# Feature evacuation moved from VectorE to ScalarE, with one semaphore for all embedding moves and a new early/late split

A Trainium2 kernel in raw Bass, reviewed for correctness before it was run.

## The reference

~~~python
import numpy as np
import jax
import jax.numpy as jnp
def _softmax(x, axis=-1):
    return jax.nn.softmax(x, axis=axis)
def _gelu(x):
    return jax.nn.gelu(x, approximate=True)
def _silu(x):
    return jax.nn.silu(x)
def _sigmoid(x):
    return jax.nn.sigmoid(x)
def _layernorm(x, axis=-1, eps=1e-05):
    m = jnp.mean(x, axis=axis, keepdims=True)
    v = jnp.var(x, axis=axis, keepdims=True)
    return (x - m) / jnp.sqrt(v + eps)
def _scatter_add(tgt, idx, src, axis=0):
    return tgt.at[idx].add(src)
def _segment_sum(src, seg, n):
    return jax.ops.segment_sum(src, seg, n)
kernel_name = 'mk_dlrm_tower_d1_rec_r8_aaba21'
def setup_inputs(seed: int=0):
    np.random.seed(seed)
    _w = jnp.asarray
    def _rec_inputs():
        import jax
        import jax.numpy as jnp
        _tk = jax.random.key(seed)
        ids = jnp.stack([jax.random.randint(jax.random.fold_in(_tk, 200 + f), (2048,), 0, v, jnp.int32) for f, v in enumerate([125000, 1000, 1250, 1250, 12500, 1250, 12500, 1000, 12500, 12500, 1000, 12500, 1250, 12500, 12500, 12500, 1250, 1000, 1250, 1250, 1000, 1250, 1000, 1250, 1250, 1250])], axis=1)
        tbl_0 = 0.05 * jax.random.normal(jax.random.fold_in(_tk, 500 + 0), (125000, 128), jnp.float32)
        tbl_1 = 0.05 * jax.random.normal(jax.random.fold_in(_tk, 500 + 1), (1000, 128), jnp.float32)
        tbl_2 = 0.05 * jax.random.normal(jax.random.fold_in(_tk, 500 + 2), (1250, 128), jnp.float32)
        tbl_3 = 0.05 * jax.random.normal(jax.random.fold_in(_tk, 500 + 3), (1250, 128), jnp.float32)
        tbl_4 = 0.05 * jax.random.normal(jax.random.fold_in(_tk, 500 + 4), (12500, 128), jnp.float32)
        tbl_5 = 0.05 * jax.random.normal(jax.random.fold_in(_tk, 500 + 5), (1250, 128), jnp.float32)
        tbl_6 = 0.05 * jax.random.normal(jax.random.fold_in(_tk, 500 + 6), (12500, 128), jnp.float32)
        tbl_7 = 0.05 * jax.random.normal(jax.random.fold_in(_tk, 500 + 7), (1000, 128), jnp.float32)
        tbl_8 = 0.05 * jax.random.normal(jax.random.fold_in(_tk, 500 + 8), (12500, 128), jnp.float32)
        tbl_9 = 0.05 * jax.random.normal(jax.random.fold_in(_tk, 500 + 9), (12500, 128), jnp.float32)
        tbl_10 = 0.05 * jax.random.normal(jax.random.fold_in(_tk, 500 + 10), (1000, 128), jnp.float32)
        tbl_11 = 0.05 * jax.random.normal(jax.random.fold_in(_tk, 500 + 11), (12500, 128), jnp.float32)
        tbl_12 = 0.05 * jax.random.normal(jax.random.fold_in(_tk, 500 + 12), (1250, 128), jnp.float32)
        tbl_13 = 0.05 * jax.random.normal(jax.random.fold_in(_tk, 500 + 13), (12500, 128), jnp.float32)
        tbl_14 = 0.05 * jax.random.normal(jax.random.fold_in(_tk, 500 + 14), (12500, 128), jnp.float32)
        tbl_15 = 0.05 * jax.random.normal(jax.random.fold_in(_tk, 500 + 15), (12500, 128), jnp.float32)
        tbl_16 = 0.05 * jax.random.normal(jax.random.fold_in(_tk, 500 + 16), (1250, 128), jnp.float32)
        tbl_17 = 0.05 * jax.random.normal(jax.random.fold_in(_tk, 500 + 17), (1000, 128), jnp.float32)
        tbl_18 = 0.05 * jax.random.normal(jax.random.fold_in(_tk, 500 + 18), (1250, 128), jnp.float32)
        tbl_19 = 0.05 * jax.random.normal(jax.random.fold_in(_tk, 500 + 19), (1250, 128), jnp.float32)
        tbl_20 = 0.05 * jax.random.normal(jax.random.fold_in(_tk, 500 + 20), (1000, 128), jnp.float32)
        tbl_21 = 0.05 * jax.random.normal(jax.random.fold_in(_tk, 500 + 21), (1250, 128), jnp.float32)
        tbl_22 = 0.05 * jax.random.normal(jax.random.fold_in(_tk, 500 + 22), (1000, 128), jnp.float32)
        tbl_23 = 0.05 * jax.random.normal(jax.random.fold_in(_tk, 500 + 23), (1250, 128), jnp.float32)
        tbl_24 = 0.05 * jax.random.normal(jax.random.fold_in(_tk, 500 + 24), (1250, 128), jnp.float32)
        tbl_25 = 0.05 * jax.random.normal(jax.random.fold_in(_tk, 500 + 25), (1250, 128), jnp.float32)
        _rk = jax.random.fold_in(_tk, 7)
        r_dense_features = -0.000520686 + 1.00062 * jax.random.normal(jax.random.fold_in(_rk, 101), (2048, 128), jnp.float32)
        W_top1 = 0.0405887 * jax.random.normal(jax.random.fold_in(_tk, 801), (607, 512), jnp.float32)
        W_top2 = 0.0441942 * jax.random.normal(jax.random.fold_in(_tk, 802), (512, 256), jnp.float32)
        W_top3 = 0.0625 * jax.random.normal(jax.random.fold_in(_tk, 803), (256, 1), jnp.float32)
        b_top1 = jnp.zeros((512,), jnp.float32)
        b_top2 = jnp.zeros((256,), jnp.float32)
        return (r_dense_features, ids, tbl_0, tbl_1, tbl_2, tbl_3, tbl_4, tbl_5, tbl_6, tbl_7, tbl_8, tbl_9, tbl_10, tbl_11, tbl_12, tbl_13, tbl_14, tbl_15, tbl_16, tbl_17, tbl_18, tbl_19, tbl_20, tbl_21, tbl_22, tbl_23, tbl_24, tbl_25, W_top1, b_top1, W_top2, b_top2, W_top3)
    r_dense_features, ids, tbl_0, tbl_1, tbl_2, tbl_3, tbl_4, tbl_5, tbl_6, tbl_7, tbl_8, tbl_9, tbl_10, tbl_11, tbl_12, tbl_13, tbl_14, tbl_15, tbl_16, tbl_17, tbl_18, tbl_19, tbl_20, tbl_21, tbl_22, tbl_23, tbl_24, tbl_25, W_top1, b_top1, W_top2, b_top2, W_top3 = _rec_inputs()
    def _L0_rec_setup():
        import jax, jax.numpy as jnp
        import numpy as np
        B, F, D = (2048, 26, 128)
        key = jax.random.key(seed)
        k1, k2 = jax.random.split(key)
        dense_features = jax.random.normal(k1, (B, D), dtype=jnp.float32)
        sparse_values = jax.random.normal(k2, (B, F, D), dtype=jnp.float32)
        return {'dense_features': dense_features, 'sparse_values': sparse_values}
    _L0_rec_all = _L0_rec_setup()
    _L0_rec_in = {k: v for k, v in _L0_rec_all.items() if k in ()}
    del _L0_rec_all
    return {'r_dense_features': r_dense_features, 'ids': ids, 'tbl_0': tbl_0, 'tbl_1': tbl_1, 'tbl_2': tbl_2, 'tbl_3': tbl_3, 'tbl_4': tbl_4, 'tbl_5': tbl_5, 'tbl_6': tbl_6, 'tbl_7': tbl_7, 'tbl_8': tbl_8, 'tbl_9': tbl_9, 'tbl_10': tbl_10, 'tbl_11': tbl_11, 'tbl_12': tbl_12, 'tbl_13': tbl_13, 'tbl_14': tbl_14, 'tbl_15': tbl_15, 'tbl_16': tbl_16, 'tbl_17': tbl_17, 'tbl_18': tbl_18, 'tbl_19': tbl_19, 'tbl_20': tbl_20, 'tbl_21': tbl_21, 'tbl_22': tbl_22, 'tbl_23': tbl_23, 'tbl_24': tbl_24, 'tbl_25': tbl_25, 'W_top1': W_top1, 'b_top1': b_top1, 'W_top2': W_top2, 'b_top2': b_top2, 'W_top3': W_top3}
def reference(r_dense_features, ids, tbl_0, tbl_1, tbl_2, tbl_3, tbl_4, tbl_5, tbl_6, tbl_7, tbl_8, tbl_9, tbl_10, tbl_11, tbl_12, tbl_13, tbl_14, tbl_15, tbl_16, tbl_17, tbl_18, tbl_19, tbl_20, tbl_21, tbl_22, tbl_23, tbl_24, tbl_25, W_top1, b_top1, W_top2, b_top2, W_top3):
    import jax
    import jax.numpy as jnp
    def _L0_rec_ref(dense_features, sparse_values):
        import jax, jax.numpy as jnp
        import numpy as np
        B, F, D = (2048, 26, 128)
        sd = jnp.einsum('bfd,bd->bf', sparse_values, dense_features)
        ss = jnp.einsum('bfd,bgd->bfg', sparse_values, sparse_values)
        iu, ju = jnp.triu_indices(F, k=1)
        pairs = ss[:, iu, ju]
        return jnp.concatenate([dense_features, sd, pairs], axis=1)
    e = jnp.stack([tbl_0[ids[:, 0]], tbl_1[ids[:, 1]], tbl_2[ids[:, 2]], tbl_3[ids[:, 3]], tbl_4[ids[:, 4]], tbl_5[ids[:, 5]], tbl_6[ids[:, 6]], tbl_7[ids[:, 7]], tbl_8[ids[:, 8]], tbl_9[ids[:, 9]], tbl_10[ids[:, 10]], tbl_11[ids[:, 11]], tbl_12[ids[:, 12]], tbl_13[ids[:, 13]], tbl_14[ids[:, 14]], tbl_15[ids[:, 15]], tbl_16[ids[:, 16]], tbl_17[ids[:, 17]], tbl_18[ids[:, 18]], tbl_19[ids[:, 19]], tbl_20[ids[:, 20]], tbl_21[ids[:, 21]], tbl_22[ids[:, 22]], tbl_23[ids[:, 23]], tbl_24[ids[:, 24]], tbl_25[ids[:, 25]]], axis=1)
    z = _L0_rec_ref(r_dense_features, e)
    z = z.reshape(z.shape[0], -1)
    h = jnp.concatenate([z, r_dense_features], axis=1)
    h = jnp.maximum(h @ W_top1 + b_top1, 0.0)
    h = jnp.maximum(h @ W_top2 + b_top2, 0.0)
    y = h @ W_top3
    return y
_drawn_inputs = setup_inputs
def setup_inputs(seed=0):
    import zlib
    import numpy as np
    out = dict(_drawn_inputs(seed))
    spreads = {'b_top1': (0.0, 0.1), 'b_top2': (0.0, 0.1)}
    factors = {}
    for name, (base, spread) in spreads.items():
        noise = np.random.default_rng([zlib.crc32(name.encode()), seed]).standard_normal(out[name].shape)
        drawn = base * np.exp(spread * noise) if base else spread * noise
        out[name] = jnp.asarray(drawn.astype(out[name].dtype))
    for name, factor in factors.items():
        out[name] = (out[name] * factor).astype(out[name].dtype)
    return out
~~~

## The kernel before

This version passed the check below.

~~~python
from contextlib import ExitStack
import numpy as np
import concourse.bass as bass
from concourse import mybir
F32 = mybir.dt.float32
F32R = mybir.dt.float32r
F16 = mybir.dt.float16
I32 = mybir.dt.int32
ALU = mybir.AluOpType
ACT = mybir.ActivationFunctionType
BATCH = 2048
D = 128
NF = 26
VOCAB = [125000, 1000, 1250, 1250, 12500, 1250, 12500, 1000, 12500, 12500, 1000, 12500, 1250,
         12500, 12500, 12500, 1250, 1000, 1250, 1250, 1000, 1250, 1000, 1250, 1250, 1250]
PICKED = [f for f in range(NF) if VOCAB[f] == min(VOCAB)]
NP = len(PICKED)
CH = 8
KR = min(VOCAB) // CH
GATHERED = [f for f in range(NF) if f not in PICKED]
NV = NF + 1
VECTORS = [NF] + GATHERED + PICKED
NR = 1 + len(GATHERED)
SLOT = 32
P = 128
TILES = BATCH // P
PAIRS_OF_TILES = TILES // 2
H1, H2 = 512, 256
M1, M2 = H1 // P, H2 // P
SHIFTS = NV // 2
NPAIR = NV * SHIFTS
KT = 3
ROWS = NV // KT
KP = ROWS * SHIFTS
WIDE = NV + SHIFTS
GROUP = 4
NG = (NR + GROUP - 1) // GROUP
GROUPS = [list(range(g * GROUP, min(g * GROUP + GROUP, NR))) for g in range(NG)]
GATHERS = [sum(s > 0 for s in slots) for slots in GROUPS]
LOOKS = NP // 2
TBANKS = 3
PASSAGE = ([x for k in range(LOOKS) for x in (("look", 0, k), ("turn", 0, k))]
           + [("turn", 0, g) for g in range(LOOKS, NG)] + [("turn", 1, g) for g in range(NG)])
BY_DVE = []
MOVER = [n not in BY_DVE for n in range(len(PASSAGE))]
assert len(PASSAGE) % TBANKS == 0
EARLY = [[0, 1, 2, 3], [9, 10, 11]]
LATE = [[4, 5, 6, 7, 8], [12, 13, 14]]
SPREAD_AT = {3: 0, 8: 1, 10: 2}
GRAM_BANKS = 2
QUADS = 4
PER_QUAD = P // QUADS
PER_BANK = PER_QUAD // GRAM_BANKS
def pair_rows():
    rows = []
    for i in range(NV):
        for t in range(1, SHIFTS + 1):
            a, b = sorted((VECTORS[i], VECTORS[(i + t) % NV]))
            if b == NF:
                rows.append(D + a)
            else:
                rows.append(D + NF + a * NF - a * (a + 1) // 2 + b - a - 1)
    return rows
def build(nc, dense, ids, ids_picked, tables, w1_pairs, w1_dense, b1, w2, b2, w3, out):
    with ExitStack() as ctx:
        def sb(name, shape, dt=F32):
            return ctx.enter_context(nc.sbuf_tensor(name, shape, dt))
        def sem(name):
            return ctx.enter_context(nc.semaphore(name))
        ident = sb("ident", [P, P])
        w1p = sb("w1p", [KP, KT, H1])
        w1d = sb("w1d", [D, 2, H1])
        w1x = sb("w1x", [D, H1])
        w2s = sb("w2s", [P, M1, H2])
        w3s = sb("w3s", [P, M2])
        b1s = sb("b1s", [P, M1])
        b2s = sb("b2s", [P, M2])
        idx = [sb(f"idx{q}", [P, NF], I32) for q in range(2)]
        rows = [sb(f"rows{q}", [P, NR, D]) for q in range(2)]
        emb = [sb(f"emb{q}", [D, P, SLOT]) for q in range(2)]
        xT = [sb(f"xT{q}", [D, P]) for q in range(2)]
        raw = [sb(f"raw{j}", [KR, CH, D]) for j in range(2)]
        high = [sb(f"high{f}", [KR, CH, D], F32R) for f in range(NP)]
        low = [sb(f"low{f}", [KR, CH, D], F32R) for f in range(NP)]
        row_i = sb("row_i", [KR, CH], I32)
        row_f = sb("row_f", [KR, CH])
        ids_int = sb("ids_int", [P, PAIRS_OF_TILES * 2 * NP], I32)
        ids_col = sb("ids_col", [P, 2, NP], F16)
        ident_h = sb("ident_h", [P, P], F16)
        hot = [sb(f"hot{f}", [KR, CH, 2 * P], F32R) for f in range(NP)]
        gram = sb("gram", [P, SLOT, WIDE])
        packed = sb("packed", [P, NPAIR])
        feat = sb("feat", [KP, KT, P])
        h1 = sb("h1", [P, M1, P])
        h2 = sb("h2", [P, M2, P])
        y_sb = sb("y_sb", [1, P])
        psT = [ctx.enter_context(nc.psum_tensor(f"psT{b}", [P, GROUP, P], F32)) for b in range(TBANKS)]
        psG = ctx.enter_context(nc.psum_tensor("psG", [P, GRAM_BANKS, 512], F32))
        psI = ctx.enter_context(nc.psum_tensor("psI", [P, 2, 2 * P], F32))
        psH1 = ctx.enter_context(nc.psum_tensor("psH1", [P, M1, P], F32))
        psF = ctx.enter_context(nc.psum_tensor("psF", [P, 4, P], F32))
        psH2 = psF
        psY = psF[0:1, KT, :]
        consts_loaded = sem("consts_loaded")
        picks_loaded = sem("picks_loaded")
        ident_zeroed = sem("ident_zeroed")
        ident_ready = sem("ident_ready")
        pads_zeroed = sem("pads_zeroed")
        w1x_ready = sem("w1x_ready")
        ids_loaded = [sem(f"ids_loaded{q}") for q in range(2)]
        dense_loaded = [sem(f"dense_loaded{q}") for q in range(2)]
        gathered = [[sem(f"gathered{q}_{g}") for g in range(NG)] for q in range(2)]
        raw_loaded = [sem(f"raw_loaded{j}") for j in range(2)]
        high_ready = sem("high_ready")
        low_ready = sem("low_ready")
        ident_h_ready = sem("ident_h_ready")
        rows_numbered = sem("rows_numbered")
        row_f_ready = sem("row_f_ready")
        ids_col_ready = sem("ids_col_ready")
        ids_spread = sem("ids_spread")
        hot_ready = sem("hot_ready")
        looked_up = sem("looked_up")
        transposed = sem("transposed")
        emb_by_act = sem("emb_by_act")
        emb_by_dve = sem("emb_by_dve")
        gram_done = sem("gram_done")
        gram_turned = sem("gram_turned")
        packed_ready = sem("packed_ready")
        feat_turned = sem("feat_turned")
        feat_ready = sem("feat_ready")
        l1_done = sem("l1_done")
        h1_ready = sem("h1_ready")
        l2_done = sem("l2_done")
        h2_ready = sem("h2_ready")
        l3_done = sem("l3_done")
        y_copied = sem("y_copied")
        y_stored = sem("y_stored")
        N_CONSTS = 6
        def moved(pair, n):
            ours = [m for m in range(len(PASSAGE)) if MOVER[m] == MOVER[n]]
            return (emb_by_act if MOVER[n] else emb_by_dve), len(ours) * pair + (ours.index(n) + 1)
        def bank_free(pair, n):
            return moved(pair, n - TBANKS) if n >= TBANKS else moved(pair - 1, n - TBANKS + len(PASSAGE))
        def before(pair, q):
            return (pair, 0) if q else (pair - 1, 1)
        block = ctx.enter_context(nc.Block())
        @block.sync
        def _(sp):
            def load(pair, q, fresh):
                if not fresh:
                    sp.wait_ge(transposed, 2 * NG * pair + (NG * q - NG))
                at = bass.ds((2 * pair + q) * P, P)
                sp.dma_start(idx[q][:, :], ids[at, :]).then_inc(ids_loaded[q], 16)
                sp.dma_start(rows[q][:, 0, :], dense[at, :]).then_inc(dense_loaded[q], 16)
            load(0, 0, True)
            load(0, 1, True)
            sp.dma_start(ids_int[:, :], ids_picked).then_inc(picks_loaded, 16)
            for k, f in enumerate(PICKED):
                if k >= 2:
                    sp.wait_ge(low_ready, k - 1)
                sp.dma_start(raw[k % 2][:, :, :], tables[f].rearrange("(p c) d -> p c d", c=CH)).then_inc(raw_loaded[k % 2], 16)
            with sp.Fori(1, PAIRS_OF_TILES) as pair:
                load(pair, 0, False)
                load(pair, 1, False)
        @block.gpsimd
        def _(pool):
            nc.gpsimd.memset(ident[:, :], 0.0).then_inc(ident_zeroed, 1)
            pool.wait_ge(ident_zeroed, 1)
            nc.gpsimd.affine_select(out=ident[:, :], in_=ident[:, :], compare_op=ALU.not_equal, fill=1.0,
                                    base=0, pattern=[[-1, P]], channel_multiplier=1).then_inc(ident_ready, 1)
            nc.gpsimd.iota(row_i[:, :], pattern=[[1, CH]], base=0, channel_multiplier=CH).then_inc(rows_numbered, 1)
            freed = pool.alloc_register("freed")
            def gather(pair, q, fresh):
                pool.wait_ge(ids_loaded[q], 16 * pair + 16)
                for g, slots in enumerate(GROUPS):
                    if not fresh:
                        pool.wait_ge(transposed, freed)
                        pool.reg_add(freed, freed, 1)
                    for s in slots:
                        if s > 0:
                            f = VECTORS[s]
                            pool.indirect_dma_start(
                                out=rows[q][:, s, :], out_offset=None, in_=tables[f],
                                in_offset=bass.IndirectOffsetOnAxis(ap=idx[q][:, f:f + 1], axis=0),
                            ).then_inc(gathered[q][g], 16)
            gather(0, 0, True)
            gather(0, 1, True)
            pool.reg_mov(freed, 1)
            with pool.Fori(1, PAIRS_OF_TILES) as pair:
                gather(pair, 0, False)
                gather(pair, 1, False)
        def emb_free(eng, pair, q):
            eng.wait_ge(gram_done, 2 * pair + (q - 1))
        def move(eng, copy, pair, q, n, fresh):
            kind, _, g = PASSAGE[n]
            bank = psT[n % TBANKS]
            if kind == "look":
                eng.wait_ge(looked_up, LOOKS * pair + (g + 1))
                if not fresh:
                    emb_free(eng, pair, 1)
                slots = slice(NR + 2 * g, NR + 2 * g + 2)
                for t in range(2):
                    last = copy(emb[t][:, :, slots], bank[:, :, :].rearrange(
                        "d (s t) b -> d t b s", t=2)[:, t, :, :])
                return last
            eng.wait_ge(transposed, 2 * NG * pair + (NG * q + g + 1))
            if not fresh:
                emb_free(eng, pair, q)
            slots = GROUPS[g]
            last = copy(emb[q][:, :, slots[0]:slots[-1] + 1],
                        bank[:, 0:len(slots), :].rearrange("d s b -> d b s"))
            if g == 0:
                if not fresh:
                    eng.wait_ge(l1_done, 2 * pair + (q - 1))
                last = copy(xT[q][:, :], bank[:, 0, :])
            return last
        @block.scalar
        def _(act):
            act.dma_start(w1p[:, :, :], w1_pairs).then_inc(consts_loaded, 16)
            act.dma_start(w1d[:, :, :], w1_dense).then_inc(consts_loaded, 16)
            act.dma_start(b1s[:, :], b1).then_inc(consts_loaded, 16)
            act.dma_start(w2s[:, :, :], w2).then_inc(consts_loaded, 16)
            act.dma_start(b2s[:, :], b2).then_inc(consts_loaded, 16)
            act.dma_start(w3s[:, :], w3).then_inc(consts_loaded, 16)
            def fill(pair, q, fresh):
                for n, x in enumerate(PASSAGE):
                    if x[1] == q and MOVER[n]:
                        move(act, nc.scalar.copy, pair, q, n, fresh).then_inc(emb_by_act, 1)
            def head(pair, q, fresh):
                act.wait_ge(l1_done, 2 * pair + (q + 1))
                act.wait_ge(l2_done, 2 * pair + q)
                for m in range(M1):
                    nc.scalar.activation(h1[:, m, :], psH1[:, m, :], ACT.Relu,
                                         bias=b1s[:, m:m + 1]).then_inc(h1_ready, 1)
                act.wait_ge(l2_done, 2 * pair + (q + 1))
                act.wait_ge(l3_done, 2 * pair + q)
                for m in range(M2):
                    nc.scalar.activation(h2[:, m, :], psH2[:, m, :], ACT.Relu,
                                         bias=b2s[:, m:m + 1]).then_inc(h2_ready, 1)
                act.wait_ge(l3_done, 2 * pair + (q + 1))
                if not fresh:
                    act.wait_ge(y_stored, 32 * pair + 16 * q)
                nc.scalar.copy(y_sb[:, :], psY).then_inc(y_copied, 1)
                act.wait_ge(y_copied, 2 * pair + (q + 1))
                act.dma_start(out[:, bass.ds((2 * pair + q) * P, P)], y_sb[:, :]).then_inc(y_stored, 16)
            for k in range(NP):
                act.wait_ge(raw_loaded[k % 2], 16 * (k // 2 + 1))
                nc.scalar.copy(high[k][:, :, :], raw[k % 2][:, :, :]).then_inc(high_ready, 1)
            fill(0, 0, True)
            act.wait_ge(consts_loaded, 16 * N_CONSTS)
            fill(0, 1, True)
            head(0, 0, True)
            with act.Fori(1, PAIRS_OF_TILES) as pair:
                fill(pair, 0, False)
                head(pair - 1, 1, False)
                fill(pair, 1, False)
                head(pair, 0, False)
            head(PAIRS_OF_TILES - 1, 1, False)
            act.wait_ge(y_stored, 16 * TILES)
        @block.vector
        def _(dve):
            def take_ids(pair, fresh):
                if not fresh:
                    dve.wait_ge(ids_spread, LOOKS * pair)
                nc.vector.tensor_copy(ids_col[:, :, :].rearrange("p t k -> p (t k)"),
                                      ids_int[:, bass.ds(2 * NP * pair, 2 * NP)]).then_inc(ids_col_ready, 1)
            def mark(pair, g, fresh):
                dve.wait_ge(ids_spread, LOOKS * pair + (g + 1))
                if not fresh:
                    dve.wait_ge(looked_up, LOOKS * pair + (g + 1 - LOOKS))
                for k in (2 * g, 2 * g + 1):
                    nc.vector.tensor_tensor(
                        hot[k][:, :, :], psI[0:KR, k % 2, :].unsqueeze(1).broadcast_to([KR, CH, 2 * P]),
                        row_f[:, :].unsqueeze(2).broadcast_to([KR, CH, 2 * P]), ALU.is_equal,
                    ).then_inc(hot_ready, 1)
            def take_features(pair, q):
                dve.wait_ge(feat_turned, 2 * pair + (q + 1))
                dve.wait_ge(l1_done, 2 * pair + q)
                nc.vector.tensor_copy(feat[:, :, :], psF[0:KP, 0:KT, :]).then_inc(feat_ready, 1)
            def turn_gram(pair, q):
                dve.wait_ge(gram_done, 2 * pair + (q + 1))
                dve.wait_ge(packed_ready, 2 * pair + q)
                for lo, n in ((0, NV), (NV, SHIFTS)):
                    src = psG[:, :, 0:PER_BANK * NV].rearrange("p k (g j) -> p j k g", j=NV)[:, 0:n, :, :]
                    dst = gram[:, :, lo:lo + n].rearrange("p i j -> p j i")
                    nc.vector.transpose(dst, src).then_inc(gram_turned, 1)
                dve.wait_ge(gram_turned, 4 * pair + (2 * q + 2))
                dve.wait_ge(feat_turned, 2 * pair + q)
                src = gram[:, :, :].rearrange("p i j -> p (i j)")[:, 1:NV * (WIDE + 1) + 1]
                src = src.rearrange("p (i j) -> p i j", j=WIDE + 1)[:, :, 0:SHIFTS]
                dst = packed[:, :].rearrange("p (i t) -> p i t", t=SHIFTS)
                nc.vector.tensor_copy(dst, src).then_inc(packed_ready, 1)
            for q in range(2):
                nc.vector.memset(emb[q][:, :, NV:SLOT], 0.0).then_inc(pads_zeroed, 1)
            dve.wait_ge(ident_ready, 1)
            nc.vector.tensor_copy(ident_h[:, :], ident[:, :]).then_inc(ident_h_ready, 1)
            dve.wait_ge(rows_numbered, 1)
            nc.vector.tensor_copy(row_f[:, :], row_i[:, :]).then_inc(row_f_ready, 1)
            dve.wait_ge(row_f_ready, 1)
            dve.wait_ge(picks_loaded, 16)
            take_ids(0, True)
            for k in range(NP):
                if k % 2 == 0:
                    mark(0, k // 2, True)
                dve.wait_ge(high_ready, k + 1)
                nc.vector.tensor_tensor(low[k][:, :, :], raw[k % 2][:, :, :], high[k][:, :, :].bitcast(F32),
                                        ALU.subtract).then_inc(low_ready, 1)
            dve.wait_ge(consts_loaded, 16 * N_CONSTS)
            nc.vector.tensor_tensor(w1x[:, :], w1d[:, 0, :], w1d[:, 1, :], ALU.add).then_inc(w1x_ready, 1)
            def prepare(pair, n, fresh, more):
                if more and n == 0:
                    take_ids(pair + 1, False)
                if more and n in SPREAD_AT:
                    mark(pair + 1, SPREAD_AT[n], False)
                if n in BY_DVE:
                    move(dve, nc.vector.tensor_copy, pair, PASSAGE[n][1], n, fresh).then_inc(emb_by_dve, 1)
            def step(pair, q, fresh, more):
                for n in EARLY[q]:
                    prepare(pair, n, fresh, more)
                take_features(*before(pair, q))
                for n in LATE[q]:
                    prepare(pair, n, fresh, more)
                turn_gram(pair, q)
            for n in EARLY[0] + LATE[0]:
                prepare(0, n, True, True)
            turn_gram(0, 0)
            step(0, 1, True, True)
            with dve.Fori(1, PAIRS_OF_TILES - 1) as pair:
                step(pair, 0, False, True)
                step(pair, 1, False, True)
            step(PAIRS_OF_TILES - 1, 0, False, False)
            step(PAIRS_OF_TILES - 1, 1, False, False)
            take_features(PAIRS_OF_TILES - 1, 1)
        @block.tensor
        def _(pe):
            def spread(pair, g, fresh):
                pe.wait_ge(ids_col_ready, pair + 1)
                if not fresh or g > 0:
                    pe.wait_ge(hot_ready, NP * pair + 2 * g)
                for j in range(2):
                    for t in range(2):
                        last = nc.tensor.matmul(psI[0:KR, j, t * P:(t + 1) * P],
                                                ids_col[:, t, 2 * g + j:2 * g + j + 1].broadcast_to([P, KR]),
                                                ident_h[:, :], start=True, stop=True)
                last.then_inc(ids_spread, 1)
            def bank_taken(pair, n, fresh):
                if not fresh or n >= TBANKS:
                    pe.wait_ge(*bank_free(pair, n))
            def look(pair, n, fresh):
                g = PASSAGE[n][2]
                pe.wait_ge(hot_ready, NP * pair + (2 * g + 2))
                bank_taken(pair, n, fresh)
                for j in range(2):
                    k = 2 * g + j
                    if fresh:
                        pe.wait_ge(low_ready, k + 1)
                    parts = [(part, c) for part in (high[k], low[k]) for c in range(CH)]
                    for m, (part, c) in enumerate(parts):
                        last = nc.tensor.matmul(psT[n % TBANKS][:, 2 * j:2 * j + 2, :], part[:, c, :], hot[k][:, c, :],
                                                start=(m == 0), stop=(m == len(parts) - 1))
                last.then_inc(looked_up, 1)
            def turn(pair, n, fresh):
                _, q, g = PASSAGE[n]
                pe.wait_ge(gathered[q][g], (16 * GATHERS[g]) * pair + 16 * GATHERS[g])
                if g == 0:
                    pe.wait_ge(dense_loaded[q], 16 * pair + 16)
                bank_taken(pair, n, fresh)
                for j, s in enumerate(GROUPS[g]):
                    last = nc.tensor.transpose(psT[n % TBANKS][:, j, :], rows[q][:, s, :], ident[:, :])
                last.then_inc(transposed, 1)
            def pass_on(pair, ns, fresh, more):
                for n in ns:
                    if more and n in SPREAD_AT:
                        spread(pair + 1, SPREAD_AT[n], False)
                    (look if PASSAGE[n][0] == "look" else turn)(pair, n, fresh)
            def products(pair, q, bank):
                if bank == 0:
                    slots = EARLY[q] + LATE[q]
                    pe.wait_ge(*moved(pair, max(n for n in slots if MOVER[n])))
                    if any(n in BY_DVE for n in slots):
                        pe.wait_ge(*moved(pair, max(n for n in slots if not MOVER[n])))
                    pe.wait_ge(gram_turned, 4 * pair + 2 * q)
                for g in range(PER_BANK):
                    for c in range(QUADS):
                        b = c * PER_QUAD + bank * PER_BANK + g
                        last = nc.tensor.matmul(
                            psG[c * SLOT:(c + 1) * SLOT, bank, g * NV:(g + 1) * NV],
                            emb[q][:, b, :], emb[q][:, b, 0:NV], start=True, stop=True)
                if bank == GRAM_BANKS - 1:
                    last.then_inc(gram_done, 1)
            def turn_features(pair, q):
                pe.wait_ge(packed_ready, 2 * pair + (q + 1))
                pe.wait_ge(y_copied, 2 * pair + q)
                for k in range(KT):
                    last = nc.tensor.transpose(psF[0:KP, k, :], packed[:, k * KP:(k + 1) * KP], ident[:, :])
                last.then_inc(feat_turned, 1)
            def layer1(pair, q):
                pe.wait_ge(feat_ready, 2 * pair + (q + 1))
                pe.wait_ge(h1_ready, (2 * M1) * pair + M1 * q)
                for m in range(M1):
                    cols = slice(m * P, (m + 1) * P)
                    nc.tensor.matmul(psH1[:, m, :], w1x[:, cols], xT[q][:, :], start=True, stop=False)
                    for k in range(KT):
                        last = nc.tensor.matmul(psH1[:, m, :], w1p[:, k, cols], feat[:, k, :],
                                                start=False, stop=(k == KT - 1))
                last.then_inc(l1_done, 1)
            def layer2(pair, q):
                pe.wait_ge(h1_ready, (2 * M1) * pair + (M1 * q + M1))
                for m in range(M2):
                    for k in range(M1):
                        last = nc.tensor.matmul(psH2[:, m, :], w2s[:, k, m * P:(m + 1) * P], h1[:, k, :],
                                                start=(k == 0), stop=(k == M1 - 1))
                last.then_inc(l2_done, 1)
            def layer3(pair, q):
                pe.wait_ge(h2_ready, (2 * M2) * pair + (M2 * q + M2))
                for k in range(M2):
                    last = nc.tensor.matmul(psY, w3s[:, k:k + 1], h2[:, k, :],
                                            start=(k == 0), stop=(k == M2 - 1))
                last.then_inc(l3_done, 1)
            def step(pair, q, fresh, more):
                done = before(pair, q)
                pass_on(pair, EARLY[q], fresh, more)
                turn_features(*done)
                pass_on(pair, LATE[q], fresh, more)
                layer1(*done)
                products(pair, q, 0)
                layer2(*done)
                products(pair, q, 1)
                layer3(*done)
            pe.wait_ge(ident_h_ready, 1)
            for g in range(LOOKS):
                spread(0, g, True)
            pass_on(0, EARLY[0] + LATE[0], True, True)
            pe.wait_ge(pads_zeroed, 2)
            products(0, 0, 0)
            products(0, 0, 1)
            pe.wait_ge(consts_loaded, 16 * N_CONSTS)
            pe.wait_ge(w1x_ready, 1)
            step(0, 1, True, True)
            with pe.Fori(1, PAIRS_OF_TILES - 1) as pair:
                step(pair, 0, False, True)
                step(pair, 1, False, True)
            step(PAIRS_OF_TILES - 1, 0, False, False)
            step(PAIRS_OF_TILES - 1, 1, False, False)
            final = (PAIRS_OF_TILES - 1, 1)
            turn_features(*final)
            layer1(*final)
            layer2(*final)
            layer3(*final)
def kernel(**inputs):
    from concourse import bacc
    from concourse.bass_utils import run_bass_kernel_spmd
    w1 = np.asarray(inputs["W_top1"])
    w2 = np.asarray(inputs["W_top2"])
    w3 = np.asarray(inputs["W_top3"])
    arrays = {
        "dense": np.asarray(inputs["r_dense_features"]),
        "ids": np.asarray(inputs["ids"]),
        "w1_pairs": w1[pair_rows()].reshape(KT, KP, H1).transpose(1, 0, 2),
        "w1_dense": np.stack([w1[:D], w1[-D:]], axis=1),
        "b1": np.asarray(inputs["b_top1"]).reshape(M1, P).T,
        "w2": w2.reshape(M1, P, H2).transpose(1, 0, 2),
        "b2": np.asarray(inputs["b_top2"]).reshape(M2, P).T,
        "w3": w3.reshape(M2, P).T,
    }
    arrays["ids_picked"] = arrays["ids"][:, PICKED].reshape(TILES, P, NP).transpose(1, 0, 2).reshape(P, -1)
    for f in range(NF):
        arrays[f"tbl_{f}"] = np.asarray(inputs[f"tbl_{f}"])
    arrays = {k: np.ascontiguousarray(v) for k, v in arrays.items()}
    nc = bacc.Bacc("TRN2", target_bir_lowering=False, num_devices=1)
    arg = {k: nc.dram_tensor(k, v.shape, mybir.dt.from_np(v.dtype), kind="ExternalInput").ap()
           for k, v in arrays.items()}
    out = nc.dram_tensor("y", [1, BATCH], F32, kind="ExternalOutput").ap()
    build(nc, arg["dense"], arg["ids"], arg["ids_picked"], [arg[f"tbl_{f}"] for f in range(NF)], arg["w1_pairs"],
          arg["w1_dense"], arg["b1"], arg["w2"], arg["b2"], arg["w3"], out)
    r = run_bass_kernel_spmd(nc, [arrays], core_ids=[0])
    return r.results[0]["y"].reshape(BATCH, 1)
~~~

## The change

The copy of the turned pair features out of PSUM leaves the Vector engine, which keeps the one-hot marks and the Gram turning, and joins the Scalar engine's stream between its early and late embedding moves. ScalarE now follows the same step shape as TensorE: early moves, features of the previous tile, late moves, head of the previous tile. Because ScalarE makes every move, the two move semaphores and the mover tables collapse into one counter, `emb_ready`. One more transpose group goes before the feature turn in the second tile of a pair.

~~~diff
--- before.py
+++ after.py
@@ -40,13 +40,11 @@
 LOOKS = NP // 2
 TBANKS = 3
 PASSAGE = ([x for k in range(LOOKS) for x in (("look", 0, k), ("turn", 0, k))]
            + [("turn", 0, g) for g in range(LOOKS, NG)] + [("turn", 1, g) for g in range(NG)])
-BY_DVE = []
-MOVER = [n not in BY_DVE for n in range(len(PASSAGE))]
 assert len(PASSAGE) % TBANKS == 0
-EARLY = [[0, 1, 2, 3], [9, 10, 11]]
-LATE = [[4, 5, 6, 7, 8], [12, 13, 14]]
+EARLY = [[0, 1, 2, 3], [9, 10, 11, 12]]
+LATE = [[4, 5, 6, 7, 8], [13, 14]]
 SPREAD_AT = {3: 0, 8: 1, 10: 2}
 GRAM_BANKS = 2
 QUADS = 4
 PER_QUAD = P // QUADS
@@ -120,10 +118,9 @@
         ids_spread = sem("ids_spread")
         hot_ready = sem("hot_ready")
         looked_up = sem("looked_up")
         transposed = sem("transposed")
-        emb_by_act = sem("emb_by_act")
-        emb_by_dve = sem("emb_by_dve")
+        emb_ready = sem("emb_ready")
         gram_done = sem("gram_done")
         gram_turned = sem("gram_turned")
         packed_ready = sem("packed_ready")
         feat_turned = sem("feat_turned")
@@ -136,12 +133,9 @@
         y_copied = sem("y_copied")
         y_stored = sem("y_stored")
         N_CONSTS = 6
         def moved(pair, n):
-            ours = [m for m in range(len(PASSAGE)) if MOVER[m] == MOVER[n]]
-            return (emb_by_act if MOVER[n] else emb_by_dve), len(ours) * pair + (ours.index(n) + 1)
-        def bank_free(pair, n):
-            return moved(pair, n - TBANKS) if n >= TBANKS else moved(pair - 1, n - TBANKS + len(PASSAGE))
+            return len(PASSAGE) * pair + (n + 1)
         def before(pair, q):
             return (pair, 0) if q else (pair - 1, 1)
         block = ctx.enter_context(nc.Block())
         @block.sync
@@ -188,45 +182,48 @@
             pool.reg_mov(freed, 1)
             with pool.Fori(1, PAIRS_OF_TILES) as pair:
                 gather(pair, 0, False)
                 gather(pair, 1, False)
-        def emb_free(eng, pair, q):
-            eng.wait_ge(gram_done, 2 * pair + (q - 1))
-        def move(eng, copy, pair, q, n, fresh):
-            kind, _, g = PASSAGE[n]
-            bank = psT[n % TBANKS]
-            if kind == "look":
-                eng.wait_ge(looked_up, LOOKS * pair + (g + 1))
-                if not fresh:
-                    emb_free(eng, pair, 1)
-                slots = slice(NR + 2 * g, NR + 2 * g + 2)
-                for t in range(2):
-                    last = copy(emb[t][:, :, slots], bank[:, :, :].rearrange(
-                        "d (s t) b -> d t b s", t=2)[:, t, :, :])
-                return last
-            eng.wait_ge(transposed, 2 * NG * pair + (NG * q + g + 1))
-            if not fresh:
-                emb_free(eng, pair, q)
-            slots = GROUPS[g]
-            last = copy(emb[q][:, :, slots[0]:slots[-1] + 1],
-                        bank[:, 0:len(slots), :].rearrange("d s b -> d b s"))
-            if g == 0:
-                if not fresh:
-                    eng.wait_ge(l1_done, 2 * pair + (q - 1))
-                last = copy(xT[q][:, :], bank[:, 0, :])
-            return last
         @block.scalar
         def _(act):
+            def emb_free(pair, q):
+                act.wait_ge(gram_done, 2 * pair + (q - 1))
+            def move(pair, q, n, fresh):
+                kind, _, g = PASSAGE[n]
+                bank = psT[n % TBANKS]
+                if kind == "look":
+                    act.wait_ge(looked_up, LOOKS * pair + (g + 1))
+                    if not fresh:
+                        emb_free(pair, 1)
+                    slots = slice(NR + 2 * g, NR + 2 * g + 2)
+                    for t in range(2):
+                        last = nc.scalar.copy(emb[t][:, :, slots], bank[:, :, :].rearrange(
+                            "d (s t) b -> d t b s", t=2)[:, t, :, :])
+                    return last
+                act.wait_ge(transposed, 2 * NG * pair + (NG * q + g + 1))
+                if not fresh:
+                    emb_free(pair, q)
+                slots = GROUPS[g]
+                last = nc.scalar.copy(emb[q][:, :, slots[0]:slots[-1] + 1],
+                            bank[:, 0:len(slots), :].rearrange("d s b -> d b s"))
+                if g == 0:
+                    if not fresh:
+                        act.wait_ge(l1_done, 2 * pair + (q - 1))
+                    last = nc.scalar.copy(xT[q][:, :], bank[:, 0, :])
+                return last
             act.dma_start(w1p[:, :, :], w1_pairs).then_inc(consts_loaded, 16)
             act.dma_start(w1d[:, :, :], w1_dense).then_inc(consts_loaded, 16)
             act.dma_start(b1s[:, :], b1).then_inc(consts_loaded, 16)
             act.dma_start(w2s[:, :, :], w2).then_inc(consts_loaded, 16)
             act.dma_start(b2s[:, :], b2).then_inc(consts_loaded, 16)
             act.dma_start(w3s[:, :], w3).then_inc(consts_loaded, 16)
-            def fill(pair, q, fresh):
-                for n, x in enumerate(PASSAGE):
-                    if x[1] == q and MOVER[n]:
-                        move(act, nc.scalar.copy, pair, q, n, fresh).then_inc(emb_by_act, 1)
+            def fill(pair, q, ns, fresh):
+                for n in ns:
+                    move(pair, q, n, fresh).then_inc(emb_ready, 1)
+            def take_features(pair, q):
+                act.wait_ge(feat_turned, 2 * pair + (q + 1))
+                act.wait_ge(l1_done, 2 * pair + q)
+                nc.scalar.copy(feat[:, :, :], psF[0:KP, 0:KT, :]).then_inc(feat_ready, 1)
             def head(pair, q, fresh):
                 act.wait_ge(l1_done, 2 * pair + (q + 1))
                 act.wait_ge(l2_done, 2 * pair + q)
                 for m in range(M1):
@@ -242,20 +239,24 @@
                     act.wait_ge(y_stored, 32 * pair + 16 * q)
                 nc.scalar.copy(y_sb[:, :], psY).then_inc(y_copied, 1)
                 act.wait_ge(y_copied, 2 * pair + (q + 1))
                 act.dma_start(out[:, bass.ds((2 * pair + q) * P, P)], y_sb[:, :]).then_inc(y_stored, 16)
+            def step(pair, q, fresh):
+                done = before(pair, q)
+                fill(pair, q, EARLY[q], fresh)
+                take_features(*done)
+                fill(pair, q, LATE[q], fresh)
+                head(*done, fresh)
             for k in range(NP):
                 act.wait_ge(raw_loaded[k % 2], 16 * (k // 2 + 1))
                 nc.scalar.copy(high[k][:, :, :], raw[k % 2][:, :, :]).then_inc(high_ready, 1)
-            fill(0, 0, True)
+            fill(0, 0, EARLY[0] + LATE[0], True)
             act.wait_ge(consts_loaded, 16 * N_CONSTS)
-            fill(0, 1, True)
-            head(0, 0, True)
+            step(0, 1, True)
             with act.Fori(1, PAIRS_OF_TILES) as pair:
-                fill(pair, 0, False)
-                head(pair - 1, 1, False)
-                fill(pair, 1, False)
-                head(pair, 0, False)
+                step(pair, 0, False)
+                step(pair, 1, False)
+            take_features(PAIRS_OF_TILES - 1, 1)
             head(PAIRS_OF_TILES - 1, 1, False)
             act.wait_ge(y_stored, 16 * TILES)
         @block.vector
         def _(dve):
@@ -272,12 +273,8 @@
                     nc.vector.tensor_tensor(
                         hot[k][:, :, :], psI[0:KR, k % 2, :].unsqueeze(1).broadcast_to([KR, CH, 2 * P]),
                         row_f[:, :].unsqueeze(2).broadcast_to([KR, CH, 2 * P]), ALU.is_equal,
                     ).then_inc(hot_ready, 1)
-            def take_features(pair, q):
-                dve.wait_ge(feat_turned, 2 * pair + (q + 1))
-                dve.wait_ge(l1_done, 2 * pair + q)
-                nc.vector.tensor_copy(feat[:, :, :], psF[0:KP, 0:KT, :]).then_inc(feat_ready, 1)
             def turn_gram(pair, q):
                 dve.wait_ge(gram_done, 2 * pair + (q + 1))
                 dve.wait_ge(packed_ready, 2 * pair + q)
                 for lo, n in ((0, NV), (NV, SHIFTS)):
@@ -306,32 +303,23 @@
                 nc.vector.tensor_tensor(low[k][:, :, :], raw[k % 2][:, :, :], high[k][:, :, :].bitcast(F32),
                                         ALU.subtract).then_inc(low_ready, 1)
             dve.wait_ge(consts_loaded, 16 * N_CONSTS)
             nc.vector.tensor_tensor(w1x[:, :], w1d[:, 0, :], w1d[:, 1, :], ALU.add).then_inc(w1x_ready, 1)
-            def prepare(pair, n, fresh, more):
-                if more and n == 0:
-                    take_ids(pair + 1, False)
-                if more and n in SPREAD_AT:
-                    mark(pair + 1, SPREAD_AT[n], False)
-                if n in BY_DVE:
-                    move(dve, nc.vector.tensor_copy, pair, PASSAGE[n][1], n, fresh).then_inc(emb_by_dve, 1)
-            def step(pair, q, fresh, more):
-                for n in EARLY[q]:
-                    prepare(pair, n, fresh, more)
-                take_features(*before(pair, q))
-                for n in LATE[q]:
-                    prepare(pair, n, fresh, more)
+            def step(pair, q, more):
+                if more:
+                    if q == 0:
+                        take_ids(pair + 1, False)
+                    for n in EARLY[q] + LATE[q]:
+                        if n in SPREAD_AT:
+                            mark(pair + 1, SPREAD_AT[n], False)
                 turn_gram(pair, q)
-            for n in EARLY[0] + LATE[0]:
-                prepare(0, n, True, True)
-            turn_gram(0, 0)
-            step(0, 1, True, True)
+            step(0, 0, True)
+            step(0, 1, True)
             with dve.Fori(1, PAIRS_OF_TILES - 1) as pair:
-                step(pair, 0, False, True)
-                step(pair, 1, False, True)
-            step(PAIRS_OF_TILES - 1, 0, False, False)
-            step(PAIRS_OF_TILES - 1, 1, False, False)
-            take_features(PAIRS_OF_TILES - 1, 1)
+                step(pair, 0, True)
+                step(pair, 1, True)
+            step(PAIRS_OF_TILES - 1, 0, False)
+            step(PAIRS_OF_TILES - 1, 1, False)
         @block.tensor
         def _(pe):
             def spread(pair, g, fresh):
                 pe.wait_ge(ids_col_ready, pair + 1)
@@ -344,9 +332,9 @@
                                                 ident_h[:, :], start=True, stop=True)
                 last.then_inc(ids_spread, 1)
             def bank_taken(pair, n, fresh):
                 if not fresh or n >= TBANKS:
-                    pe.wait_ge(*bank_free(pair, n))
+                    pe.wait_ge(emb_ready, moved(pair, n - TBANKS))
             def look(pair, n, fresh):
                 g = PASSAGE[n][2]
                 pe.wait_ge(hot_ready, NP * pair + (2 * g + 2))
                 bank_taken(pair, n, fresh)
@@ -374,12 +362,9 @@
                         spread(pair + 1, SPREAD_AT[n], False)
                     (look if PASSAGE[n][0] == "look" else turn)(pair, n, fresh)
             def products(pair, q, bank):
                 if bank == 0:
-                    slots = EARLY[q] + LATE[q]
-                    pe.wait_ge(*moved(pair, max(n for n in slots if MOVER[n])))
-                    if any(n in BY_DVE for n in slots):
-                        pe.wait_ge(*moved(pair, max(n for n in slots if not MOVER[n])))
+                    pe.wait_ge(emb_ready, moved(pair, LATE[q][-1]))
                     pe.wait_ge(gram_turned, 4 * pair + 2 * q)
                 for g in range(PER_BANK):
                     for c in range(QUADS):
                         b = c * PER_QUAD + bank * PER_BANK + g
~~~

## The check

The check is the build for the chip, then a run in the instruction-level simulator with its race detector on. The run must end, and the outputs must be finite and agree with the reference within bounds. The ways it can end:

A. it passes
B. a data race: two accesses to the same memory (SBUF, PSUM or DRAM) that nothing orders, a PSUM bank conflict among them
C. a semaphore race: a wait that different increments can meet, or an increment or clear that is not ordered with a wait and can change what the wait sees
D. deadlock or hang: instructions wait on each other for ever, whether the build finds the cycle, the simulator stops, or the run times out
E. NaN or inf turns up in an output or on the way
F. wrong values: finite, but they differ from the reference by more than the check allows
G. a read of memory that was never written or still holds another tile's data, or an access out of bounds
H. the build refuses the kernel: no space, an operand or instruction that the hardware rules do not allow, or a check of the builder such as low-precision accumulation
I. the chip stops the program with an error

## The review, before the run

Derived sizes: NP=6, LOOKS=3, NR=21, NG=6 and 15 passages, with n=0..8 for q=0 and n=9..14 for q=1.

**Deadlock from the new ScalarE order (the place that deserves the least trust).** ScalarE now blocks in `take_features` between its early and late moves, while TensorE needs those moves to free `psT` banks.
- q=0: TensorE issues 0..3, then `turn_features`, then 4..8. Passages 4, 5 and 6 need moves 1, 2 and 3, all early. Passage 7 needs move 4, which follows `take_features`; that waits only on `feat_turned`, issued before passage 4.
- q=1: 9..12, then the turn, then 13 and 14. Passage 12 needs move 9, and 13 and 14 need moves 10 and 11, all early.
- `turn_features(pair, q)` needs `packed_ready` from VectorE and `y_copied >= 2*pair+q`, which the preceding ScalarE `head` gave.
- The `l1_done >= 2*pair+q` wait in `take_features` is for the previous tile's layer 1, issued one TensorE step earlier.
- `head(*done)` follows the late moves. TensorE runs `layer1(*done)` after its late passages, so the two streams agree. No cycle found.

**`emb_ready` counts.** ScalarE increments once per passage in order: 0–3, 4–8, 9–12, 13–14, so 15 per pair. `moved(pair, n - TBANKS)` gives 15·pair+n−2. The old wrapped form gave 15(pair−1)+n+13, the same number. For n=0 it names passage 12 of the previous pair, which used bank 0 as well. `products` waits for `LATE[q][-1]`, counts 9 and 15 in pair 0. A single engine increments it, so no wait is ambiguous.

**`feat`.** ScalarE writes it and TensorE reads it in `layer1` behind `feat_ready`. The next write waits on `l1_done`.

**`psF` (one bank: features, `psH2` and `psY`).** Only ScalarE reads it now.
- Feature read: behind `feat_turned`.
- Layer 2 write: after `layer1`, which waited on `feat_ready`.
- Layer 3 write: after all `h2_ready` increments.
- Next turn: waits on `y_copied`.

TensorE and ScalarE never hold this bank together.

**`packed`, `gram`, `psG`.** VectorE lost the `feat_turned` wait inside `take_features`, but `turn_gram` keeps `dve.wait_ge(feat_turned, 2 * pair + q)` before it overwrites `packed`. Reuse of `gram` is held by `packed_ready`, and reuse of `psG` by `gram_turned`.

**VectorE marks.** Step q=0 does `take_ids(pair+1)`, marks 0 and 1, then `turn_gram`; step q=1 does mark 2, then `turn_gram`. TensorE's spreads at n=3, 8 and 10 wait on `hot_ready` 6(pair+1)+0, +2 and +4, each met by an earlier mark. The spread at n=10 needs mark 1, issued in step q=0. Writes to `hot` still wait on `looked_up`, and `psI` alternates as before.

**`emb` and `xT`.** `emb_free` and the `l1_done` guard keep their values. Look moves write both tiles' slots behind `gram_done >= 2*pair`. `xT[q]` waits for `l1_done >= 2*pair+q-1`, the last layer 1 that read it.

**First and last trips.** ScalarE fills 0..8, waits for the constants, then `step(0, 1, True)` takes features and head of (0,0), where `l1_done >= 0` and `l2_done >= 0` hold at once. Its loop covers pairs 1..7 and (7,1) is finished outside: 16 feature copies against 16 turns and 16 layer 1 runs. `y_stored` waits are 16 for (0,1) and 32·pair for (pair,0), as before. VectorE still performs 16 `turn_gram` calls and stops marking in pair 7, as TensorE stops spreading.

**Gathers.** Passage 12 now precedes the feature turn. It waits on `gathered[1][3]`, whose reload depends on `ids_loaded[1]` and on `transposed` counts of the previous pair, so no path leads back to ScalarE's moves or feature copies of this pair.

**Build and numerics.** No use of `MOVER`, `BY_DVE`, `bank_free`, `emb_by_*` or `prepare` remains. The ScalarE copy is fp32 PSUM to fp32 SBUF, 117 partitions by 384 elements, the same kind as its existing moves. PSUM stays at 3+2+1+1+1 = 8 banks.

Chances: A 94%, B 1.5%, C 0.5%, D 2%, E 0.3%, F 0.7%, G 0.3%, H 0.5%, I 0.2%.

Forecast: A

## The result

The version passed the check.

## Why

The run shows one fact: the check ended clean for this version, as it did for the version before. No trial with a line removed is shown, so the explanation below is read from the code, and every slip named in it is not run.

**ScalarE now blocks between moves.** On TensorE, `turn_features(*done)` sits between the passages of `EARLY[q]` and those of `LATE[q]`. On ScalarE, `take_features(*done)` sits between the moves of the same two lists.

There are three `psT` banks, and passage n waits for move n−3 through `pe.wait_ge(emb_ready, moved(pair, n - TBANKS))`. The early passages of q=0 need moves up to 0, and those of q=1 (9 to 12) need moves 6 to 9. Moves 6 to 8 belong to the ScalarE step before, and moves 0 and 9 come first in their own steps. So no bank wait keeps TensorE from reaching the feature turn. ScalarE then leaves its `feat_turned` wait and makes the late moves.

The slip would be to put ScalarE's `take_features` in front of the early moves. TensorE's passage 12 stands before `turn_features`. ScalarE's move 9 would stand after `take_features`. Passage 12 would wait for move 9, and ScalarE would wait for `feat_turned`, so both would stop. The same holds for passage 3 and move 0. With the old `EARLY[1]` of three passages, q=1 would not have had this cycle.

**The end of a step.** TensorE runs `layer1(*done)` after the late passages. ScalarE runs `head(*done, fresh)` after the late moves. `products` waits for the last late move, and none of these moves waits for `head` of the same step. The turn's `y_copied` wait has a threshold of zero in the first step and is otherwise met by the head at the end of the preceding ScalarE step.

**One counter for the moves.** ScalarE alone increments `emb_ready`, in passage order, 15 times per pair. `moved(pair, n - TBANKS)` is 15·pair+n−2. For n=0 that is 15(pair−1)+13, which is passage 12 of the pair before. Since 12 and 0 are equal modulo 3, it is the last user of the same bank. `assert len(PASSAGE) % TBANKS == 0` keeps this true. For passages 3 to 8, for example, a threshold one lower would let TensorE write a bank that ScalarE may still be reading.

**`psF`.** Features, layer 2 and layer 3 share one bank. ScalarE is now its only reader, and TensorE its only writer. The feature read follows `feat_turned`. Layer 2 writes after `layer1` has waited for `feat_ready`. Layer 3 follows `h2_ready`, and the next turn follows `y_copied`.

**`packed` and `feat`.** VectorE keeps `dve.wait_ge(feat_turned, 2 * pair + q)` before it overwrites `packed`. In TensorE order, `products` also comes after the previous tile's feature turn, so `gram_done` points the same way. For `feat`, ScalarE waits for `l1_done` and TensorE waits for `feat_ready`.

**VectorE marks.** As before the change, mark 1 waits for the spread at passage 8, which from pair 1 on stands behind the feature turn. That turn needs `packed_ready` from the previous `turn_gram`, already earlier in VectorE's order. So this path closes no cycle.

**Trips.** VectorE makes 2+12+2 = 16 Gram turns. ScalarE makes 1+14+1 = 16 feature copies, matching TensorE's 16 feature turns.

The evidence does not settle which waits are strictly needed, how close the result lies to the bounds, or whether the change made the kernel faster.

## On a chip

A simulator pass does not show the chip's timing, and nothing shown is a run on a chip. The Trainium skill's page "PSUM — Partial Sum Buffer" says that two engines in one bank and quadrant at once raise an error and can return wrong data, so the waits on `psT` and `psF` must hold there too; by the code they order every hand-over.

## The review in hindsight

The forecast was right. The deciding step was to lay ScalarE's new order against TensorE's and check the bank waits: "Passage 12 needs move 9, and 13 and 14 need moves 10 and 11, all early." For q=1 this rules out the cycle that the change could most easily have made; the q=0 line does the same for passages 4 to 7 but does not name passage 3, which needs move 0. Finding the threshold equal to the old 15(pair−1)+n+13 settled the merged counter.

Three more small flaws remain. The review says that `take_features` "waits only on `feat_turned`", although it also waits on `l1_done`; a later bullet covers that wait. The remark that "`psI` alternates as before" is loose: each spread overwrites both halves of the same tensor, and the `ids_spread` and `hot_ready` waits order spread against mark. The review also does not say that four early passages over three banks are what bar `take_features` from a place in front of the early moves. None of these changes the result.

## What to carry to other kernels

When work moves from one in-order engine to another, write the two engines' new orders side by side and check, for each wait, that what satisfies it does not stand behind a wait for something that the waiter does only later. Count buffers against the passages issued before the blocking step: with three banks, the fourth passage needs the first move of its own step. When several counters become one, check that no wait on it can be met by different increments (here a single engine makes every increment in the counted order), recompute the threshold at the wrap from one trip to the next, and check that the number of passages is a multiple of the number of banks.
